# A change to a kernel

A Trainium2 kernel in Tile. Each change is traced through the code before it is run; then its result is given, and at the end why.

## The inputs

The reference program's inputs, by name, type and shape:

~~~text
x: float32 [16, 96, 64, 64]
L0_conv_fc1_w: float32 [96, 96]
L0_conv_fc1_b: float32 [96]
L0_conv_fc1_s: float32 [96]
L0_conv_fc1_t: float32 [96]
L0_conv_ew: float32 [192, 192]
L0_conv_eb: float32 [192]
L0_conv_es: float32 [192]
L0_conv_et: float32 [192]
L0_conv_fc2_w: float32 [96, 192]
L0_conv_fc2_b: float32 [96]
L0_conv_fc2_s: float32 [96]
L0_conv_fc2_t: float32 [96]
L1_conv_ln_g: float32 [2, 96]
L1_conv_ln_b: float32 [2, 96]
L1_conv_in_w: float32 [2, 96, 384]
L1_conv_conv_w: float32 [2, 192, 4]
L1_conv_conv_b: float32 [2, 192]
L1_conv_xproj_w: float32 [2, 192, 38]
L1_conv_dt_w: float32 [2, 6, 192]
L1_conv_dt_b: float32 [2, 192]
L1_conv_A_log: float32 [2, 192, 16]
L1_conv_Dp: float32 [2, 192]
L1_conv_out_w: float32 [2, 192, 96]
L1_conv_gp_w: float32 [96, 96]
L1_conv_gp_b: float32 [96]
L1_conv_fus_w: float32 [96, 192]
L1_conv_fus_b: float32 [96]
L1_conv_bn_g: float32 [96]
L1_conv_bn_b: float32 [96]
~~~

## The kernel

This version passes the check below.

~~~python
from collections import deque
from contextlib import ExitStack
from functools import partial
import concourse.bass as bass
import concourse.tile as tile
from concourse import mybir
from concourse.masks import make_identity
from concourse._compat import with_exitstack
F32 = mybir.dt.float32
U16 = mybir.dt.uint16
AF = mybir.ActivationFunctionType
ALU = mybir.AluOpType
AX = mybir.AxisListType
PSUM = bass.MemoryType.PSUM
DRAM = bass.MemoryType.DRAM
@with_exitstack
def tile_conv_knn_mamba(ctx: ExitStack, tc: tile.TileContext, w: dict, out: bass.AP):
    nc = tc.nc
    x = w["x"]
    NB, C, H, W = x.shape
    L = H * W
    WS = 8
    NN = WS * WS
    K = 9
    KO = K - 1
    NQ = H // WS
    NW = W // WS
    NP = NW // 2
    Q = 512
    QH = Q // 2
    QJ = Q // 128
    O = w["L0_conv_ew"].shape[1]
    NS = w["L1_conv_A_log"].shape[2]
    R = w["L1_conv_dt_w"].shape[1]
    D = w["L1_conv_dt_w"].shape[2]
    NL = w["L1_conv_ln_g"].shape[0]
    NT = w["L1_conv_conv_w"].shape[1]
    HALO = NT - 1
    CB = 64
    NB3 = D // CB
    NPR = NS // 2
    EPS = 1e-5
    assert C == 96 and O == 2 * C and D == 2 * C and WS * W == Q and D == 128 + CB and NN == CB
    const = ctx.enter_context(tc.tile_pool(name="const", bufs=1))
    dram1 = ctx.enter_context(tc.tile_pool(name="dram1", bufs=1, space=DRAM))
    dram = ctx.enter_context(tc.tile_pool(name="dram", bufs=3, space=DRAM))
    ident = const.tile([128, 128], F32, name="ident")
    make_identity(nc, ident)
    cmat = const.tile([C, C], F32, name="cmat")
    nc.vector.tensor_scalar(cmat, ident[:C, :C], -1.0 / C, None, ALU.add)
    node = const.tile([NN, 1], F32, name="node")
    nc.gpsimd.iota(node, pattern=[[0, 1]], base=0, channel_multiplier=1, allow_small_or_imprecise_dtypes=True)
    neg1 = const.tile([128, 1], F32, name="neg1")
    nc.vector.memset(neg1, -1.0)
    eps_t = const.tile([128, 1], F32, name="eps_t")
    nc.vector.memset(eps_t, EPS)
    NOH = 2
    ohs = []
    for i in range(NOH):
        oh = const.tile([128, 2, NN, KO], F32, name=f"oh{i}")
        for j in range(2):
            nc.vector.tensor_copy(
                oh[NN:128, j], ident[NN:128, NN:128].unsqueeze(2).to_broadcast([NN, NN, KO])
            )
        ohs.append(oh)
    NHS = 2
    own = const.tile([NN + 1, NN], F32, name="own")
    nc.vector.memset(own, -0.5)
    nc.vector.tensor_copy(own[:NN], ident[:NN, :NN])
    hss = []
    for i in range(NHS):
        hs = const.tile([NN + 1, NW, NN], F32, name=f"hs{i}")
        nc.vector.tensor_scalar(hs[:NN], ident[:NN, :NN].unsqueeze(1).to_broadcast([NN, NW, NN]), -1e30, None, ALU.mult)
        hss.append(hs)
    def load(name, shape, src):
        t = const.tile(shape, F32, name=name)
        nc.sync.dma_start(out=t, in_=src)
        return t
    def column(name, key, n=1):
        src = w[key].rearrange("(n p o) -> p n o", n=n, o=1)
        return load(name, [C, n, 1], src)
    def compact(name, src):
        t = const.tile([128, 2], F32, name=name)
        src = src.rearrange("(p o) -> p o", o=1)
        nc.sync.dma_start(out=t[:, 0:1], in_=src[:128])
        for h in range(2):
            nc.sync.dma_start(out=t[h * CB : (h + 1) * CB, 1:2], in_=src[128:])
        return t
    def rows(name, src, n):
        t = const.tile([128, 3, n], F32, name=name)
        nc.vector.memset(t, 0.0)
        nc.sync.dma_start(out=t[:, 0, :], in_=src[:128])
        for h in range(2):
            nc.sync.dma_start(out=t[h * CB : (h + 1) * CB, 1 + h, :], in_=src[128:])
        return t
    fc1T = load("fc1T", [C, C], w["L0_conv_fc1_w"])
    fc1_b, fc1_s, fc1_t = (column(f"fc1_{k}", f"L0_conv_fc1_{k}") for k in "bst")
    ewT = load("ewT", [C, 2, O], w["L0_conv_ew"].rearrange("(j p) o -> p j o", p=C))
    e_b, e_s, e_t = (compact(f"e{k}", w[f"L0_conv_e{k}"]) for k in "bst")
    fc2T = rows("fc2T", w["L0_conv_fc2_w"], C)
    fc2_b, fc2_s, fc2_t = (column(f"fc2_{k}", f"L0_conv_fc2_{k}") for k in "bst")
    srow = load("fc2_srow", [128, C], w["L0_conv_fc2_s"].unsqueeze(0).to_broadcast([128, C]))
    nc.vector.tensor_tensor(fc2T, fc2T, srow.unsqueeze(1).to_broadcast([128, 3, C]), ALU.mult)
    for bb, ss, tt in ((fc1_b, fc1_s, fc1_t), (e_b, e_s, e_t), (fc2_b, fc2_s, fc2_t)):
        nc.vector.tensor_tensor(bb, bb, ss, ALU.mult)
        nc.vector.tensor_tensor(bb, bb, tt, ALU.add)
    ewd = const.tile([C, O], F32, name="ewd")
    nc.vector.tensor_tensor(ewd, ewT[:, 0, :], ewT[:, 1, :], ALU.subtract)
    ew1 = ewT[:, 0, :]
    ew2 = ewT[:, 1, :]
    dup = ident.rearrange("p (h c) -> p h c", h=2)
    fold = const.tile([128, CB], F32, name="fold")
    nc.vector.tensor_tensor(fold, dup[:, 0], dup[:, 1], ALU.add)
    bsel = const.tile([R + 2 * NS + 1, NPR, 128], F32, name="bsel")
    nc.vector.tensor_copy(
        bsel.rearrange("k p (h c) -> k (p h) c", h=2),
        ident[: R + 2 * NS + 1, R : R + NS].unsqueeze(2).to_broadcast([R + 2 * NS + 1, NS, CB]),
    )
    ones_c = const.tile([C, 1], F32, name="ones_c")
    nc.vector.memset(ones_c, 1.0)
    mhalf = const.tile([128, QJ], F32, name="mhalf")
    nc.vector.memset(mhalf, -0.5)
    NHN = 2
    hns = []
    for i in range(NHN):
        t = const.tile([C + 1, HALO + Q], F32, name=f"hn{i}")
        nc.vector.memset(t, 1.0)
        hns.append(t)
    dbls = []
    for i in range(2):
        t = const.tile([R + 2 * NS + 1, Q], F32, name=f"dbl{i}")
        nc.vector.memset(t, 1.0)
        dbls.append(t)
    conv_in, z_in, conv_b, xproj, dt_w, a_neg, dp_diag, out_w = ([] for _ in range(8))
    with tc.tile_pool(name="setup", bufs=2) as sp, tc.tile_pool(name="setup_ps", bufs=2, space=PSUM) as spp:
        for i in range(NL):
            iw = sp.tile([C, 2 * D], F32, tag="iw", name=f"in_w{i}")
            nc.sync.dma_start(out=iw, in_=w["L1_conv_in_w"][i])
            g = sp.tile([C, 1], F32, tag="g", name=f"g{i}")
            nc.sync.dma_start(out=g, in_=w["L1_conv_ln_g"][i].rearrange("(p o) -> p o", o=1))
            lb = sp.tile([C, C + 1], F32, tag="lb", name=f"lb{i}")
            nc.vector.memset(lb, 0.0)
            nc.sync.dma_start(out=lb[:, C : C + 1], in_=w["L1_conv_ln_b"][i].rearrange("(p o) -> p o", o=1))
            gw = sp.tile([C, 2 * D], F32, tag="gw", name=f"gw{i}")
            nc.vector.tensor_scalar(gw, iw, g, None, ALU.mult)
            cm = sp.tile([C, C + 1], F32, tag="cm", name=f"cm{i}")
            nc.vector.memset(cm, 0.0)
            nc.vector.tensor_copy(cm[:, :C], cmat)
            pb = spp.tile([C + 1, 2 * D], F32, tag="pb", name=f"pb{i}")
            nc.tensor.matmul(pb, lhsT=cm, rhs=gw, start=True, stop=False)
            nc.tensor.matmul(pb, lhsT=lb, rhs=iw, start=False, stop=True)
            wz = const.tile([C + 1, D], F32, name=f"z_in{i}")
            nc.vector.tensor_copy(wz, pb[:, D:])
            z_in.append(wz)
            cw = sp.tile([C + 1, NT, D], F32, tag="cw", name=f"cw{i}")
            nc.sync.dma_start(
                out=cw.rearrange("p k d -> p (k d)"),
                in_=w["L1_conv_conv_w"][i].rearrange("k d -> (k d)").unsqueeze(0).to_broadcast([C + 1, NT * D]),
            )
            wc = const.tile([C + 1, NT, D], F32, name=f"conv_in{i}")
            nc.vector.tensor_tensor(wc, cw, pb[:, :D].unsqueeze(1).to_broadcast([C + 1, NT, D]), ALU.mult)
            conv_in.append(wc)
            conv_b.append(compact(f"conv_b{i}", w["L1_conv_conv_b"][i]))
            xproj.append(rows(f"xproj{i}", w["L1_conv_xproj_w"][i], R + 2 * NS))
            out_w.append(rows(f"out_w{i}", w["L1_conv_out_w"][i], C))
            dw = const.tile([R + 2 * NS + 1, D], F32, name=f"dt_w{i}")
            nc.vector.memset(dw, 0.0)
            nc.sync.dma_start(out=dw[:R], in_=w["L1_conv_dt_w"][i])
            nc.sync.dma_start(out=dw[R + 2 * NS :], in_=w["L1_conv_dt_b"][i].rearrange("(o d) -> o d", o=1))
            dt_w.append(dw)
            an = const.tile([128, NB3, NPR], F32, name=f"a{i}")
            for k in range(NB3):
                for h in range(2):
                    nc.sync.dma_start(
                        out=an[h * CB : (h + 1) * CB, k, :],
                        in_=w["L1_conv_A_log"][i].rearrange("(k c) (n h) -> h k c n", c=CB, h=2)[h, k],
                    )
            nc.scalar.activation(an, an, AF.Exp)
            nc.vector.tensor_scalar(an, an, -1.0, None, ALU.mult)
            a_neg.append(an)
            dp = compact(f"dp{i}", w["L1_conv_Dp"][i])
            dd = const.tile([128, 2, 128], F32, name=f"dp_diag{i}")
            for j in range(2):
                nc.vector.tensor_scalar(dd[:, j, :], ident, dp[:, j : j + 1], None, ALU.mult)
            dp_diag.append(dd)
    gpT = load("gpT", [C, C], w["L1_conv_gp_w"])
    gp_b = column("gp_b", "L1_conv_gp_b")
    fusT = load("fusT", [C, 2, C], w["L1_conv_fus_w"].rearrange("(j p) o -> p j o", p=C))
    fus_b = column("fus_b", "L1_conv_fus_b")
    bn_g = column("bn_g", "L1_conv_bn_g")
    bn_b = column("bn_b", "L1_conv_bn_b")
    stats = const.tile([C, NB * NQ, nc.vector.BN_STATS_DIM], F32, name="stats")
    x1_d = [dram1.tile([C, L], F32, name=f"x1_d{b}") for b in range(NB)]
    o_d = [dram1.tile([C, L], F32, name=f"o_d{b}") for b in range(NB)]
    main = ExitStack()
    pr = main.enter_context(tc.tile_pool(name="ring", bufs=2))
    pb = main.enter_context(tc.tile_pool(name="ps_b", bufs=1, space=PSUM))
    pd = main.enter_context(tc.tile_pool(name="ps_d", bufs=3, space=PSUM))
    py = main.enter_context(tc.tile_pool(name="ps_y", bufs=1, space=PSUM))
    pm = main.enter_context(tc.tile_pool(name="ps_m", bufs=2, space=PSUM))
    seqs = {}
    between = deque()
    NDA = 12
    TABLE = object()
    means = {}
    gcs = {}
    NSEQ = 13
    def half(h):
        return slice(h * CB, (h + 1) * CB)
    def by_pixel(src, name):
        ps = pm.tile([128, QJ], F32, tag="mm", name=name)
        for j in range(QJ):
            nc.tensor.matmul(
                ps[:, j : j + 1],
                lhsT=src.rearrange("c (p j) -> c j p", j=QJ)[:, j, :],
                rhs=ones_c,
                start=True,
                stop=True,
            )
        return ps
    nodes_of = {}
    chosen_of = {}
    def nearest(b, q):
        nm = f"{b}_{q}"
        xr = pr.tile([C, Q], F32, tag="seq", name=f"x_{nm}", bufs=NSEQ)
        seqs[b, q] = xr
        nc.sync.dma_start(out=xr, in_=x[b].rearrange("c h w -> c (h w)")[:, bass.ts(q, Q)])
        yield
        yield
        pf = pm.tile([C, Q], F32, tag="mm", name=f"pf_{nm}")
        nc.tensor.matmul(pf, lhsT=fc1T, rhs=xr, start=True, stop=True)
        y = pr.tile([C, Q], F32, tag="y0", name=f"y_{nm}")
        nodes_of[b, q] = y
        nc.scalar.activation(
            y.rearrange("p (w r c) -> p r w c", w=NW, r=WS),
            pf.rearrange("p (r w c) -> p r w c", r=WS, w=NW),
            AF.Identity,
            bias=fc1_b[:, 0, :],
            scale=fc1_s[:, 0, :],
        )
        yield
        sq = pr.tile([C, Q], F32, tag="sq", name=f"sq_{nm}")
        nc.gpsimd.tensor_tensor(sq, y, y, ALU.mult)
        yield
        ps = by_pixel(sq, f"ss_{nm}")
        r4 = pr.tile([128, 3, QJ], F32, tag="r4", name=f"r4_{nm}")
        nc.vector.tensor_scalar(r4[:, 0], ps, 1e-24, None, ALU.max)
        nc.vector.tensor_copy(r4[:, 1], ps)
        yield
        nc.gpsimd.tensor_tensor(r4[:, 0], r4[:, 0], mhalf, ALU.pow)
        nc.gpsimd.tensor_tensor(r4[:, 1], r4[:, 1], r4[:, 0], ALU.mult)
        nc.gpsimd.tensor_tensor(r4[:, 1], r4[:, 1], r4[:, 0], ALU.mult)
        yield
        r4_d = dram.tile([2, Q], F32, tag="r4_d", name=f"r4d_{nm}")
        nc.sync.dma_start(out=r4_d.rearrange("t (p j) -> p t j", j=QJ), in_=r4[:, 0:2])
        rn = pr.tile([C, Q], F32, tag="rs", name=f"rn_{nm}")
        nc.sync.dma_start(out=rn, in_=r4_d[0:1, :].to_broadcast([C, Q]))
        hs = hss[(b * NQ + q) % NHS]
        nc.sync.dma_start(out=hs[NN : NN + 1].rearrange("o w j -> o (w j)"), in_=r4_d[1:2, :])
        yield
        yield
        xn = pr.tile([C, Q], F32, tag="xn", name=f"xn_{nm}", bufs=1)
        nc.gpsimd.tensor_tensor(xn, y, rn, ALU.mult)
        yield
        sc = pm.tile([128, NP, NN], F32, tag="mm", name=f"sc_{nm}")
        hs4 = hs.rearrange("k (p h) j -> k p h j", h=2)
        for h in range(2):
            nc.tensor.matmul(sc[half(h)], lhsT=own, rhs=hs4[:, :, h, :], start=True, stop=False)
            for p in range(NP):
                nodes = xn[:, bass.ts(2 * p + h, NN)]
                nc.tensor.matmul(sc[half(h), p, :], lhsT=nodes, rhs=nodes, start=False, stop=(p == NP - 1))
        scs = pr.tile([128, NP, NN], F32, tag="scs", name=f"scs_{nm}", bufs=1)
        nc.scalar.copy(scs, sc)
        yield
        idx = pr.tile([128, NP, KO], U16, tag="idx", name=f"idx_{nm}")
        for p in range(NP):
            m1 = pr.tile([128, KO], F32, tag="m1", name=f"m1_{nm}_{p}")
            nc.vector.max(m1, scs[:, p, :])
            nc.vector.max_index(idx[:, p, :], m1, scs[:, p, :])
            if p % 2:
                yield
        idx_d = dram.tile([NP, 128, KO], U16, tag="idx_d", name=f"idxd_{nm}")
        nc.sync.dma_start(out=idx_d.rearrange("p i k -> i p k"), in_=idx)
        chosen_of[b, q] = idx_d
    def edges(b, q):
        nm = f"{b}_{q}"
        y = nodes_of.pop((b, q))
        idx_d = chosen_of.pop((b, q))
        hqa = pr.tile([128, Q], F32, tag="hqa", name=f"hqa_{nm}", bufs=1)
        hqb = pr.tile([128, QH], F32, tag="hqb", name=f"hqb_{nm}", bufs=1)
        hqa4 = hqa.rearrange("p (r w c) -> p w r c", r=WS, w=NW)
        hqb4 = hqb.rearrange("p (r w c) -> p w r c", r=WS, w=NP)
        for hf in range(2):
            idb = pr.tile([NN, NP, NN * KO], U16, tag="idb", name=f"idb_{nm}_{hf}", bufs=1)
            nc.sync.dma_start(
                out=idb.rearrange("j w n -> j (w n)"),
                in_=idx_d.rearrange("(s p) i k -> s (p i k)", s=2)[hf : hf + 1].to_broadcast([NN, NP * NN * KO]),
            )
            yield
            yield
            vus = []
            for p in range(2):
                oh = ohs[p]
                used = pr.tile([NN, 1], F32, tag="used", name=f"used_{nm}_{hf}_{p}")
                nc.vector.tensor_scalar(
                    oh[0:NN].rearrange("j w i k -> j w (i k)"),
                    idb[:, 2 * p : 2 * p + 2, :],
                    node,
                    0.0,
                    ALU.is_equal,
                    ALU.add,
                    accum_out=used,
                )
                pv = pm.tile([128, 2, O], F32, tag="mm", name=f"pv_{nm}_{hf}_{p}")
                for h in range(2):
                    nodes = y[:, bass.ts(4 * hf + 2 * p + h, NN)]
                    nc.tensor.matmul(pv[0:NN, h, :], lhsT=nodes, rhs=ew2, start=True, stop=True)
                    nc.tensor.matmul(pv[NN:128, h, :], lhsT=nodes, rhs=ewd, start=True, stop=True)
                vu = pr.tile([128, 2, O], F32, tag="vu", name=f"vu_{nm}_{hf}_{p}")
                nc.scalar.copy(vu, pv)
                vus.append(vu)
                yield
            for p in range(2):
                ohw = [ohs[p][:, h].rearrange("j i k -> j (i k)") for h in range(2)]
                for part in range(3):
                    t = pm.tile([128, Q], F32, tag="mm", name=f"t_{nm}_{hf}_{p}_{part}")
                    if part < 2:
                        nc.tensor.matmul(t, lhsT=vus[p][:, part, :128], rhs=ohw[part], start=True, stop=True)
                    else:
                        for h in range(2):
                            nc.tensor.matmul(
                                t[half(h)], lhsT=vus[p][:, h, 128:], rhs=ohw[h], start=True, stop=True
                            )
                    g = pr.tile([128, Q], F32, tag="da", name=f"g_{nm}_{hf}_{p}_{part}", bufs=NDA)
                    j = part // 2
                    nc.scalar.activation(g, t, AF.Gelu, bias=e_b[:, j : j + 1], scale=e_s[:, j : j + 1])
                    w2 = 2 * hf + p
                    between.append(
                        partial(
                            nc.vector.tensor_reduce,
                            hqb4[:, w2] if part == 2 else hqa4[:, 2 * w2 + part],
                            g.rearrange("p (r c k) -> p r c k", r=WS, k=KO),
                            AX.X,
                            ALU.max,
                        )
                    )
                if p == 0:
                    yield TABLE
            if hf == 0:
                t = pm.tile([128, Q], F32, tag="mm", name=f"ta_{nm}")
                nc.tensor.matmul(t, lhsT=ew1[:, :128], rhs=y, start=True, stop=True)
                sa = pr.tile([128, Q], F32, tag="sa", name=f"sa_{nm}", bufs=1)
                nc.scalar.activation(
                    sa.rearrange("p (r w c) -> p r w c", r=WS, w=NW),
                    t.rearrange("p (w r c) -> p r w c", r=WS, w=NW),
                    AF.Gelu,
                    bias=e_b[:, 0:1],
                    scale=e_s[:, 0:1],
                )
                t = pm.tile([128, QH], F32, tag="mm", name=f"tb_{nm}")
                y4 = y.rearrange("c (p h i) -> c h p i", h=2, i=NN)
                for h in range(2):
                    nc.tensor.matmul(t[half(h)], lhsT=ew1[:, 128:], rhs=y4[:, h], start=True, stop=True)
                sb = pr.tile([128, QH], F32, tag="sb", name=f"sb_{nm}", bufs=1)
                nc.scalar.activation(
                    sb.rearrange("p (r w c) -> p r w c", r=WS, w=NP),
                    t.rearrange("p (w r c) -> p r w c", r=WS, w=NP),
                    AF.Gelu,
                    bias=e_b[:, 1:2],
                    scale=e_s[:, 1:2],
                )
            nc.scalar.preload_act_table_set("natural_log_exp_and_others")
            yield
            if hf == 0:
                yield
                yield
        yield
        yield
        nc.vector.tensor_tensor(hqa, hqa, sa, ALU.max)
        nc.vector.tensor_tensor(hqb, hqb, sb, ALU.max)
        yield
        pf = pm.tile([C, Q], F32, tag="mm", name=f"pf2_{nm}")
        nc.tensor.matmul(pf, lhsT=fc2T[:, 0, :], rhs=hqa, start=True, stop=False)
        pf4 = pf.rearrange("o (r p h c) -> o h r p c", r=WS, h=2, c=WS)
        for h in range(2):
            nc.tensor.matmul(
                pf4[:, h],
                lhsT=fc2T[:, 1 + h, :],
                rhs=hqb.rearrange("k (r p c) -> k r p c", r=WS, c=WS),
                start=False,
                stop=(h == 1),
            )
        yield
        xr = seqs[b, q]
        nc.vector.scalar_tensor_tensor(xr, pf, fc2_b[:, 0, :], xr, ALU.add, ALU.add)
        nc.sync.dma_start(out=x1_d[b][:, bass.ts(q, Q)], in_=xr)
        if q == 0:
            means[b] = pr.tile([C, NQ], F32, tag="mean", name=f"mean_{b}")
        nc.vector.reduce_sum(means[b][:, q : q + 1], xr, AX.X)
        yield
    def pooled(b):
        mean = pr.tile([C, 1], F32, tag="mean1", name=f"mean1_{b}")
        nc.vector.reduce_sum(mean, means.pop(b), AX.X)
        yield
        pg = pm.tile([C, 1], F32, tag="mm", name=f"pg_{b}")
        nc.tensor.matmul(pg, lhsT=gpT, rhs=mean, start=True, stop=True)
        gp = pr.tile([C, 1], F32, tag="gp", name=f"gp_{b}")
        nc.scalar.activation(gp, pg, AF.Relu, bias=gp_b[:, 0, :], scale=1.0 / L)
        yield
        pg2 = pm.tile([C, 1], F32, tag="mm", name=f"pg2_{b}")
        nc.tensor.matmul(pg2, lhsT=fusT[:, 1, :], rhs=gp, start=True, stop=True)
        gc = pr.tile([C, 1], F32, tag="gc", name=f"gc_{b}")
        nc.vector.tensor_tensor(gc, pg2, fus_b[:, 0, :], ALU.add)
        gcs[b] = gc
    items = [(b, i, k) for b in range(NB) for i in range(NL) for k in range(NQ)]
    NI = len(items)
    made = {}
    def norm(n):
        b, i, k = items[n]
        nm = f"{b}_{i}_{k}"
        seq = seqs[b, k]
        hn = hns[n % NHN]
        if k == 0:
            nc.gpsimd.memset(hn[:, :HALO], 0.0)
        else:
            nc.gpsimd.tensor_copy(hn[:, :HALO], hns[(n - 1) % NHN][:, Q:])
        pc = pm.tile([C, Q], F32, tag="mm", name=f"pc_{nm}")
        nc.tensor.matmul(pc, lhsT=cmat, rhs=seq, start=True, stop=True)
        sq = pr.tile([C, Q], F32, tag="sq", name=f"sqv_{nm}")
        nc.scalar.activation(sq, pc, AF.Square)
        yield
        pv = by_pixel(sq, f"pvar_{nm}")
        v4 = pr.tile([128, QJ], F32, tag="v4", name=f"v4_{nm}")
        nc.vector.tensor_scalar(v4, pv, 1.0 / C, EPS, ALU.mult, ALU.add)
        yield
        nc.gpsimd.tensor_tensor(v4, v4, mhalf, ALU.pow)
        yield
        rs_d = dram.tile([128, QJ], F32, tag="rs_d", name=f"rsd_{nm}")
        nc.sync.dma_start(out=rs_d, in_=v4)
        rs = pr.tile([C, Q], F32, tag="rs", name=f"rs_{nm}")
        nc.sync.dma_start(out=rs, in_=rs_d.rearrange("p j -> (p j)").unsqueeze(0).to_broadcast([C, Q]))
        yield
        yield
        nc.gpsimd.tensor_tensor(hn[:C, HALO:], seq, rs, ALU.mult)
    def prelude(n):
        b, i, k = items[n]
        nm = f"{b}_{i}_{k}"
        hn = hns[n % NHN]
        xc = pr.tile([128, Q + QH], F32, tag="xc", name=f"xc_{nm}")
        z = pr.tile([128, Q + QH], F32, tag="z", name=f"z_{nm}", bufs=3)
        def project(wt, taps, part, out, bias):
            ps = pm.tile([128, QH if part else Q], F32, tag="mm", name=f"pj{part}_{nm}_{taps}")
            for t in range(taps):
                off = HALO + 1 - taps + t
                if part == 0:
                    nc.tensor.matmul(
                        ps, lhsT=wt[:, t, :128], rhs=hn[:, off : off + Q], start=(t == 0), stop=(t == taps - 1)
                    )
                    continue
                for h in range(2):
                    nc.tensor.matmul(
                        ps[half(h)],
                        lhsT=wt[:, t, 128:],
                        rhs=hn[:, off + h * QH : off + (h + 1) * QH],
                        start=(t == 0),
                        stop=(t == taps - 1),
                    )
            nc.scalar.activation(out[:, Q:] if part else out[:, :Q], ps, AF.Silu, bias=bias)
        project(conv_in[i], NT, 0, xc, conv_b[i][:, 0:1])
        yield TABLE
        project(conv_in[i], NT, 1, xc, conv_b[i][:, 1:2])
        for part in range(2):
            project(z_in[i].unsqueeze(1), 1, part, z, 0.0)
        nc.scalar.preload_act_table_set("natural_log_exp_and_others")
        yield
        yield
        dbl = dbls[n % 2]
        ps = pm.tile([R + 2 * NS, Q], F32, tag="mm", name=f"pd_{nm}")
        nc.tensor.matmul(ps, lhsT=xproj[i][:, 0, :], rhs=xc[:, :Q], start=True, stop=False)
        for h in range(2):
            nc.tensor.matmul(
                ps[:, bass.ts(h, QH)], lhsT=xproj[i][:, 1 + h, :], rhs=xc[:, Q:], start=False, stop=(h == 1)
            )
        nc.scalar.copy(dbl[: R + 2 * NS], ps)
        yield
        c_d = dram.tile([NS, Q], F32, tag="c_d", name=f"cd_{nm}")
        nc.sync.dma_start(out=c_d, in_=dbl[R + NS : R + 2 * NS, :])
        e = pr.tile([128, Q + QH], F32, tag="e", name=f"e_{nm}", bufs=1)
        rl = pr.tile([128, Q + QH], F32, tag="rl", name=f"rl_{nm}", bufs=1)
        va = pm.tile([128, Q], F32, tag="mm", name=f"pdta_{nm}")
        nc.tensor.matmul(va, lhsT=dt_w[i][:, :128], rhs=dbl, start=True, stop=True)
        vb = pm.tile([128, QH], F32, tag="mm", name=f"pdtb_{nm}")
        for h in range(2):
            nc.tensor.matmul(
                vb[half(h)], lhsT=dt_w[i][:, 128:], rhs=dbl[:, bass.ts(h, QH)], start=True, stop=True
            )
        for v, cols in ((va, slice(0, Q)), (vb, slice(Q, Q + QH))):
            nc.scalar.activation(e[:, cols], v, AF.Abs)
            nc.scalar.activation(rl[:, cols], v, AF.Relu)
        nc.scalar.activation(e, e, AF.Exp, scale=-1.0)
        s1 = pr.tile([128, Q + QH], F32, tag="s1", name=f"s1_{nm}", bufs=1)
        nc.scalar.activation(s1, e, AF.Identity, bias=1.0)
        ln = pr.tile([128, Q + QH], F32, tag="ln", name=f"ln_{nm}", bufs=1)
        nc.scalar.activation(ln, s1, AF.Ln)
        nc.scalar.activation(s1, s1, AF.Identity, bias=neg1)
        yield
        nc.gpsimd.tensor_tensor(e, e, s1, ALU.subtract)
        nc.gpsimd.tensor_tensor(ln, ln, e, ALU.add)
        yield
        nc.gpsimd.tensor_tensor(ln, ln, rl, ALU.add)
        nc.gpsimd.tensor_tensor(s1, ln, xc, ALU.mult)
        yield
        pairs = []
        for what, src in (("delta", ln), ("u", s1)):
            t = pr.tile([128, NB3, Q], F32, tag=what, name=f"{what}_{nm}")
            for h in range(2):
                for k in range(2):
                    nc.sync.dma_start(out=t[half(h), k, :], in_=src[half(k), :Q])
                for k in range(2):
                    nc.sync.dma_start(out=t[half(h), 2, bass.ts(k, QH)], in_=src[half(k), Q:])
            pairs.append(t)
        made[n] = (xc, z, dbl, c_d, *pairs)
    def chosen(n, p):
        b, i, k = items[n]
        nm = f"{b}_{i}_{k}_{p}"
        _, _, _, c_d, delta, _ = made[n]
        ct = pr.tile([128, Q], F32, tag="ct", name=f"ct_{nm}", bufs=4)
        for h in range(2):
            nc.sync.dma_start(out=ct[half(h)], in_=c_d[2 * p + h : 2 * p + h + 1, :].to_broadcast([CB, Q]))
        das = []
        for c in range(NB3):
            da = pr.tile([128, Q], F32, tag="da", name=f"da_{nm}_{c}", bufs=NDA)
            nc.scalar.activation(da, delta[:, c, :], AF.Exp, scale=a_neg[i][:, c, p : p + 1])
            das.append(da)
        return ct, das
    def bcast(n, p):
        bt = pb.tile([128, Q], F32, tag="bt", name=f"bt_{n}_{p}")
        nc.tensor.matmul(bt, lhsT=bsel[:, p, :], rhs=made[n][2], start=True, stop=True)
        return bt
    def times_b(n, p, c, bt):
        db = pd.tile([128, Q], F32, tag="db", name=f"db_{n}_{p}_{c}")
        nc.vector.tensor_tensor(db, made[n][5][:, c, :], bt, ALU.mult)
        return db
    def folded(n, p, hb, y):
        i = items[n][1]
        xc = made[n][0]
        if p == 0:
            nc.tensor.matmul(y[0], lhsT=dp_diag[i][:, 0, :], rhs=xc[:, :Q], start=True, stop=False)
            nc.tensor.matmul(y[1], lhsT=dp_diag[i][:, 1, :], rhs=xc[:, Q:], start=True, stop=False)
        for h in range(2):
            nc.tensor.matmul(y[0][half(h)], lhsT=fold, rhs=hb[:, h, :], start=False, stop=(p == NPR - 1))
        for h in range(2):
            nc.tensor.matmul(
                y[1][half(h)], lhsT=fold, rhs=hb[:, 2, bass.ts(h, QH)], start=False, stop=(p == NPR - 1)
            )
    def gate(n, y):
        z = made[n][1]
        nc.vector.tensor_tensor(z[:, :Q], z[:, :Q], y[0], ALU.mult)
        nc.vector.tensor_tensor(z[:, Q:], z[:, Q:], y[1], ALU.mult)
    def tail(n):
        b, i, k = items[n]
        nm = f"{b}_{i}_{k}"
        seq = seqs[b, k]
        z = made[n][1]
        po = pm.tile([C, Q], F32, tag="mm", name=f"pow_{nm}")
        nc.tensor.matmul(po, lhsT=out_w[i][:, 0, :], rhs=z[:, :Q], start=True, stop=False)
        for h in range(2):
            nc.tensor.matmul(
                po[:, bass.ts(h, QH)], lhsT=out_w[i][:, 1 + h, :], rhs=z[:, Q:], start=False, stop=(h == 1)
            )
        nc.vector.tensor_tensor(seq, seq, po, ALU.add)
        del made[n]
        if i == NL - 1:
            yield
            po = pm.tile([C, Q], F32, tag="mm", name=f"po_{nm}")
            nc.tensor.matmul(po, lhsT=fusT[:, 0, :], rhs=seq, start=True, stop=True)
            o = pr.tile([C, Q], F32, tag="o", name=f"o_{nm}", bufs=1)
            nc.scalar.activation(o, po, AF.Identity, bias=gcs[b])
            yield
            nc.vector.bn_stats(stats[:, b * NQ + k, :], o)
            nc.sync.dma_start(out=o_d[b][:, bass.ts(k, Q)], in_=o)
    def drain(*several):
        several = list(several)
        while several:
            several = [g for g in several if next(g, several) is not several]
            while between:
                between.popleft()()
    main.enter_context(tc.manual_schedule())
    drain(nearest(0, 0))
    for q in range(NQ):
        drain(*([nearest(0, q + 1)] if q + 1 < NQ else []), edges(0, q))
    for n in range(3):
        drain(norm(n))
        if n < 2:
            drain(prelude(n))
    AHEAD = 2
    order = [(n, p) for n in range(NI) for p in range(NPR)]
    coming = deque(order)
    soon = {}
    def ahead():
        if coming:
            t = coming.popleft()
            soon[t] = chosen(*t)
    for _ in range(AHEAD):
        ahead()
    bt = bcast(*order[0])
    first = times_b(*order[0], 0, bt)
    ending = iter(())
    going = []
    held = False
    state = y = behind = None
    near_row = NQ
    edge_row = NQ
    for m, (n, p) in enumerate(order):
        b, i, k = items[n]
        nm = f"{b}_{i}_{k}"
        after = order[m + 1] if m + 1 < len(order) else None
        if n % 2 == 1 and p == 0 and near_row < NB * NQ:
            going.append(nearest(*divmod(near_row, NQ)))
            near_row += 1
        if n % 2 == 0 and p == 6 and edge_row < near_row:
            going.append(edges(*divmod(edge_row, NQ)))
            edge_row += 1
        if p == 0 and k == 0:
            state = pr.tile([128, NPR, NB3], F32, tag="state", name=f"state_{nm}")
        if p == 0 and i == 0 and k == 4:
            going.append(pooled(b))
        if p == 7 and n + 3 < NI:
            going.insert(0, norm(n + 3))
        if p == 5 and n + 2 < NI:
            going.insert(0, prelude(n + 2))
        ct, das = soon.pop((n, p))
        dbs = [first, times_b(n, p, 1, bt), times_b(n, p, 2, bt)]
        if after is not None:
            bt = bcast(*after)
        if p == 0 and behind is not None:
            folded(*behind, y)
        hb = pr.tile([128, NB3, Q], F32, tag="hb", name=f"hb_{nm}_{p}", bufs=3)
        for c in range(NB3):
            if c == 1 and p == 1 and n:
                gate(n - 1, y)
                ending = tail(n - 1)
            if c == 2 and after is not None:
                first = times_b(*after, 0, bt)
            nc.vector.tensor_tensor_scan(
                hb[:, c, :], das[c], dbs[c], state[:, p, c : c + 1] if k else 0.0, ALU.mult, ALU.add
            )
            if between:
                between.popleft()()
        if p > 1:
            next(ending, None)
        if not held:
            ahead()
        held = False
        still = []
        for steps in going:
            step = next(steps, going)
            held = held or step is TABLE
            if step is not going:
                still.append(steps)
        going = still
        if p and behind is not None:
            if p == 1:
                y = [
                    py.tile([128, Q], F32, tag="ya", name=f"ya_{nm}"),
                    py.tile([128, QH], F32, tag="yb", name=f"yb_{nm}"),
                ]
            folded(*behind, y)
        if k + 1 < NQ:
            nc.gpsimd.tensor_copy(state[:, p, :].unsqueeze(2), hb[:, :, Q - 1 : Q])
        nc.gpsimd.tensor_tensor(hb, hb, ct.unsqueeze(1).to_broadcast([128, NB3, Q]), ALU.mult)
        behind = (n, p, hb)
        while not held and len(soon) < AHEAD and coming:
            ahead()
    folded(*behind, y)
    gate(NI - 1, y)
    drain(tail(NI - 1))
    main.close()
    mv = const.tile([C, nc.vector.BN_AGGR_DIM], F32, name="mv")
    nc.vector.bn_aggr(mv, stats.rearrange("p n s -> p (n s)"))
    gain = const.tile([C, 1], F32, name="gain")
    nc.scalar.activation(gain, mv[:, 1:2], AF.Sqrt, bias=eps_t[:C])
    nc.vector.reciprocal(gain, gain)
    nc.vector.tensor_tensor(gain, gain, bn_g[:, 0, :], ALU.mult)
    shift = const.tile([C, 1], F32, name="shift")
    nc.vector.tensor_tensor(shift, mv[:, 0:1], gain, ALU.mult)
    nc.vector.tensor_tensor(shift, bn_b[:, 0, :], shift, ALU.subtract)
    F = L // 2
    with tc.tile_pool(name="bn", bufs=3) as pn:
        for b in range(NB):
            for h in range(2):
                cols = bass.ts(h, F)
                o = pn.tile([C, F], F32, tag="o", name=f"bo_{b}_{h}")
                nc.sync.dma_start(out=o, in_=o_d[b][:, cols])
                r = pn.tile([C, F], F32, tag="r", name=f"br_{b}_{h}")
                nc.sync.dma_start(out=r, in_=x1_d[b][:, cols])
                nc.scalar.activation(o, o, AF.Identity, bias=shift, scale=gain)
                nc.vector.tensor_tensor(o, o, r, ALU.add)
                nc.scalar.dma_start(out=out[b].rearrange("c h w -> c (h w)")[:, cols], in_=o)
_SWAPPED = ("L1_conv_conv_w",)
_TRANSPOSED = ("L0_conv_fc1_w", "L0_conv_ew", "L0_conv_fc2_w", "L1_conv_gp_w", "L1_conv_fus_w")
def kernel(**inputs):
    import numpy as np
    import concourse.bacc as bacc
    from concourse.bass_utils import run_bass_kernel_spmd
    nc = bacc.Bacc("TRN2", target_bir_lowering=False, num_devices=1)
    arrays, aps = {}, {}
    for name, a in inputs.items():
        a = np.asarray(a)
        a = np.swapaxes(a, 1, 2) if name in _SWAPPED else a.T if name in _TRANSPOSED else a
        a = np.ascontiguousarray(a)
        arrays[f"in_{name}"] = a
        aps[name] = nc.dram_tensor(f"in_{name}", a.shape, mybir.dt.from_np(a.dtype), kind="ExternalInput").ap()
    out = nc.dram_tensor("out", arrays["in_x"].shape, F32, kind="ExternalOutput").ap()
    with tile.TileContext(nc) as tc:
        tile_conv_knn_mamba(tc, aps, out)
    r = run_bass_kernel_spmd(nc, [arrays], core_ids=[0])
    return r.results[0]["out"]
~~~

## The check

Each version is built for the chip and then run in the instruction-level simulator with its race detector on. The run must end, and the outputs must be finite and agree with the reference within bounds. A version can fail by a data race, a semaphore race, a deadlock, NaN or inf, wrong values, a read of memory that it has not written, or a refusal by the build. The simulator fills memory that was never written with NaN and refuses most reads of bytes that still belong to an earlier tile. Tile gives a tile its slot at its first write; tiles of one tag take their slots in the order in which the code first writes them, while other ready work may be reordered; a deadlock over slots is found when the kernel is built.

## Change 1, to the kernel above

~~~diff
--- before.py
+++ after.py
@@ -243,10 +243,10 @@
         nc.gpsimd.tensor_tensor(sq, y, y, ALU.mult)
         yield
         ps = by_pixel(sq, f"ss_{nm}")
+        yield
         r4 = pr.tile([128, 3, QJ], F32, tag="r4", name=f"r4_{nm}")
         nc.vector.tensor_scalar(r4[:, 0], ps, 1e-24, None, ALU.max)
         nc.vector.tensor_copy(r4[:, 1], ps)
-        yield
         nc.gpsimd.tensor_tensor(r4[:, 0], r4[:, 0], mhalf, ALU.pow)
         nc.gpsimd.tensor_tensor(r4[:, 1], r4[:, 1], r4[:, 0], ALU.mult)
         nc.gpsimd.tensor_tensor(r4[:, 1], r4[:, 1], r4[:, 0], ALU.mult)
@@ -257,6 +257,7 @@
         nc.sync.dma_start(out=rn, in_=r4_d[0:1, :].to_broadcast([C, Q]))
         hs = hss[(b * NQ + q) % NHS]
         nc.sync.dma_start(out=hs[NN : NN + 1].rearrange("o w j -> o (w j)"), in_=r4_d[1:2, :])
+        yield
         yield
         yield
         xn = pr.tile([C, Q], F32, tag="xn", name=f"xn_{nm}", bufs=1)
@@ -404,11 +405,13 @@
         yield
         pg = pm.tile([C, 1], F32, tag="mm", name=f"pg_{b}")
         nc.tensor.matmul(pg, lhsT=gpT, rhs=mean, start=True, stop=True)
+        yield
         gp = pr.tile([C, 1], F32, tag="gp", name=f"gp_{b}")
         nc.scalar.activation(gp, pg, AF.Relu, bias=gp_b[:, 0, :], scale=1.0 / L)
         yield
         pg2 = pm.tile([C, 1], F32, tag="mm", name=f"pg2_{b}")
         nc.tensor.matmul(pg2, lhsT=fusT[:, 1, :], rhs=gp, start=True, stop=True)
+        yield
         gc = pr.tile([C, 1], F32, tag="gc", name=f"gc_{b}")
         nc.vector.tensor_tensor(gc, pg2, fus_b[:, 0, :], ALU.add)
         gcs[b] = gc
@@ -430,9 +433,9 @@
         nc.scalar.activation(sq, pc, AF.Square)
         yield
         pv = by_pixel(sq, f"pvar_{nm}")
+        yield
         v4 = pr.tile([128, QJ], F32, tag="v4", name=f"v4_{nm}")
         nc.vector.tensor_scalar(v4, pv, 1.0 / C, EPS, ALU.mult, ALU.add)
-        yield
         nc.gpsimd.tensor_tensor(v4, v4, mhalf, ALU.pow)
         yield
         rs_d = dram.tile([128, QJ], F32, tag="rs_d", name=f"rsd_{nm}")
@@ -568,6 +571,7 @@
             nc.tensor.matmul(
                 po[:, bass.ts(h, QH)], lhsT=out_w[i][:, 1 + h, :], rhs=z[:, Q:], start=False, stop=(h == 1)
             )
+        yield
         nc.vector.tensor_tensor(seq, seq, po, ALU.add)
         del made[n]
         if i == NL - 1:
@@ -615,17 +619,17 @@
         b, i, k = items[n]
         nm = f"{b}_{i}_{k}"
         after = order[m + 1] if m + 1 < len(order) else None
-        if n % 2 == 1 and p == 0 and near_row < NB * NQ:
+        if n % 2 == 1 and p == 5 and near_row < NB * NQ:
             going.append(nearest(*divmod(near_row, NQ)))
             near_row += 1
-        if n % 2 == 0 and p == 6 and edge_row < near_row:
+        if n > 1 and n % 2 == 1 and p == 6 and edge_row < NB * NQ:
             going.append(edges(*divmod(edge_row, NQ)))
             edge_row += 1
         if p == 0 and k == 0:
             state = pr.tile([128, NPR, NB3], F32, tag="state", name=f"state_{nm}")
         if p == 0 and i == 0 and k == 4:
             going.append(pooled(b))
-        if p == 7 and n + 3 < NI:
+        if p == 3 and n + 3 < NI:
             going.insert(0, norm(n + 3))
         if p == 5 and n + 2 < NI:
             going.insert(0, prelude(n + 2))
@@ -637,28 +641,29 @@
             folded(*behind, y)
         hb = pr.tile([128, NB3, Q], F32, tag="hb", name=f"hb_{nm}_{p}", bufs=3)
         for c in range(NB3):
-            if c == 1 and p == 1 and n:
-                gate(n - 1, y)
-                ending = tail(n - 1)
+            if c == 1:
+                if p == 1 and n:
+                    gate(n - 1, y)
+                    ending = tail(n - 1)
+                if p > 1:
+                    next(ending, None)
+                if not held:
+                    ahead()
+                held = False
+                still = []
+                for steps in going:
+                    step = next(steps, going)
+                    held = held or step is TABLE
+                    if step is not going:
+                        still.append(steps)
+                going = still
             if c == 2 and after is not None:
                 first = times_b(*after, 0, bt)
             nc.vector.tensor_tensor_scan(
                 hb[:, c, :], das[c], dbs[c], state[:, p, c : c + 1] if k else 0.0, ALU.mult, ALU.add
             )
-            if between:
+            if between and p not in (0, 1):
                 between.popleft()()
-        if p > 1:
-            next(ending, None)
-        if not held:
-            ahead()
-        held = False
-        still = []
-        for steps in going:
-            step = next(steps, going)
-            held = held or step is TABLE
-            if step is not going:
-                still.append(steps)
-        going = still
         if p and behind is not None:
             if p == 1:
                 y = [
~~~

### Trace

1. The diff, hunk by hunk.
- `nearest`: the yield moves between `by_pixel` (tag "mm") and its Vector reads into `r4`. One yield is added before `xn`.
- `pooled`: a yield falls between the `pg` matmul and `gp`, and another between the `pg2` matmul and `gc`. Both are "mm".
- `norm`: the yield moves between `by_pixel` ("mm") and `v4`.
- `tail`: a yield is added between the first `po` matmuls ("mm") and the add into `seq`.
- Main loop launches: `nearest` moves to odd n, p=5. `edges` moves to odd n above 1, p=6. `norm(n+3)` moves to p=3.
- Main loop body: tail step, `ahead` and generator steps move into c==1, before the scan of c=1. `between` is not popped at p 0 and 1.

2. Shapes. `WS * W == Q` gives W=64, NW=8 and NP=4. The tests `p == 7` and `k == 4` fit NPR=8 and NQ=8. With H=64, two layers and 16 images there are NI=256 items. Write m=8n+p.

3. Is `chosen_of` filled before `edges` pops it? `nearest` now has 13 yields before `idx_d`, so it finishes 13 iterations after launch. Launch at (1,5) is m=13, giving m=26. `edges` for that row starts at (3,6), m=30. The distance is the same for every later row, so this closes with four iterations to spare.

4. Is x1 ready for the last row of image 1? `edges` of row 15 starts at (17,6), m=142. Its yields are 8 for hf=0, 6 for hf=1, then 2, 1 and 1, so `xr` and the mean column are written at segment 18, m=160, which is (20,0). `pooled(1)` is appended at (20,0), behind `edges` in `going`, so its `means.pop` comes after that write. `norm(23)` starts at (20,3). Both hold, the first within the same round.

5. Is `hn` overwritten early? `norm(n+3)` at (n,3) rewrites the buffer of item n+1, whose `prelude` read it at (n-1,5) and (n-1,6). The halo source is item n+2, whose final multiply is segment 5 of a norm started at (n-1,3), hence (n,0). `prelude(n+2)` reads at (n,5). All three close.

6. Rings. "rs": `rn` lives from (n+1,3) to (n+1,6) and norm's `rs` from p=6 to the next p=0, so two slots suffice. "y0": a row's last read is `edges` segment 11, 28 iterations after its `nearest` launch. The second later row writes y after 34. "seq": row 13 is loaded at (11,5), while row 0's last use is `tail(8)` at (9,4). "z": item n+2 writes at (n,6), after `tail(n-1)` read its slot at (n,2). These close.

7. `soon` and TABLE. `prelude` yields TABLE at p=5 and `edges` at p=2, never in adjacent iterations. With AHEAD=2, one held round leaves the next key present. For "da", the peak at (n+1,2) is 9 plus 3 `g` tiles, exactly NDA=12. The six reduces are popped 2, 3 and 1 at p=2, 3 and 4, so skipping p 0 and 1 leaves nothing behind. Closed.

8. Tag "mm" has two slots (`pm` with `bufs=2`), and four tiles now stay live across a yield. Can two be held while a third tile's reader stands ahead of theirs? Taken per item:
- `tail`'s `po`: from p=2 to 3.
- `norm`'s `pv`: from 4 to 5.
- `nearest`'s `ps`: from 1 to 2 on even n.
- `pooled`'s `pg`: from 1 to 2 when i=0 and k=4.
- `pooled`'s `pg2`: from 3 to 4.

9. The overlap to trace is n=4. `edges(1,0)` was appended at (3,6), so segments 0 to 3 run at (3,6), (3,7), (4,0) and (4,1). `pooled(0)` is appended at (4,0), behind it. It sums the means at (4,0) and at (4,1) writes `pg`, then yields. `nearest(1,1)`, launched at (3,5), wrote its `ps` at (4,1) as well. Both slots are held at the end of (4,1).

10. Iteration (4,2), c==1. `next(ending, None)` runs first, as `ending` was set at (4,1). `tail(3)` segment 0 writes `po`, which must wait for a slot. `nearest` next emits its Vector reads of `ps`. Ahead of them stand scans, products on a `bt` already issued and the `is_equal` step of `edges`, so `ps` is freed and `po` takes that slot. The slots now hold `pg` and `po`, neither read yet.

11. Still in (4,2), `edges` stands before `pooled` in `going`. It is at segment 4 (four yields passed), so it issues `t = pm.tile([128, Q], F32, tag="mm", ...)`, its matmul, and `nc.scalar.activation(g, t, AF.Gelu, ...)`. The matmul of `t` needs `pg` or `po` released.

12. Who releases `pg`? `nc.scalar.activation(gp, pg, AF.Relu, ...)`, in `pooled`'s next step, after the Gelus on the ScalarE queue. The Trainium skill's PSUM page says ScalarE and VectorE queues are strict FIFO. The Gelu waits for `t`, so `gp` cannot run.

13. Who releases `po`? `nc.vector.tensor_tensor(seq, seq, po, ALU.add)`, now behind the new yield, at (4,3) c==1. Before it on VectorE, at the end of c=1 in (4,2), `between.popleft()()` issues the reduce of the first `g`, since p=2 is not in (0,1). That reduce waits for the Gelu, hence for `t`.

14. Could order be relaxed? The section runs under `tc.manual_schedule()`, whose body is not printed; its name and the code's explicit interleaving point to code order on each engine. Slots are in any case claimed in the order of first writes: `pg`, `po`, `t`. Before the change, `pg` with `gp`, and `po` with its add, were in one step, so neither stayed unread across another generator's step.

15. The other overlaps, briefly. At an ordinary even n, `po` alone is held while `edges` rotates its `t` tiles through the other slot, which progresses. At n=20 `edges` row 15 is past its `t` tiles at (20,0), but `edges(2,0)`, appended at (19,6), issues its own as `edges(1,0)` does at n=4. The n=4 collision does not need `ps`.

16. Forecast: data order and ring reuse elsewhere hold. At (4,2) the wait `t` → release of `pg` or `po` → ScalarE or VectorE work queued behind `t`'s own readers closes a cycle over the two "mm" slots. With code order kept it is met on every run, and the build should report it as a deadlock before any value is computed.

Verdict before the run: it deadlocks (chance of passing: 7 in 100).

### Result

The version deadlocked.

~~~text
DeadlockException: Deadlock detected!
Tile t_1_0_0_0_0_3407 (needed by I-3408, InstMatmult from kernel.py::329) is waiting for a slot of tag 'mm' of pool 'ps_m' (bufs=2); all of that tag's slots are held by pg_0_3362, pow_0_0_3_3386.
Tile ct_0_0_4_6_3511 (needed by I-3512, InstDMACopy from kernel.py::532) is waiting for a slot of tag 'ct' of pool 'ring' (bufs=4); all of that tag's slots are held by ct_0_0_4_2_3276, ct_0_0_4_3_3320, ct_0_0_4_4_3390, ct_0_0_4_5_3493.
If the tiles on a line above must be live at the same time, raise bufs= for their tag or give some of them another tag.
  line 720, in kernel: with tile.TileContext(nc) as tc:
~~~

## Trying a fix

Steps 9 to 13 found this fault: `t_1_0_0_0_0_3407` lacks an "mm" slot, with both (`bufs=2`) held by `pg_0_3362` and `pow_0_0_3_3386`. The `ct_0_0_4_6_3511` line is likely a consequence. Reading `pg` in its own step frees it; the yield before `gp` is the line undone.

~~~diff
--- before.py
+++ after.py
@@ -406,5 +406,4 @@
         pg = pm.tile([C, 1], F32, tag="mm", name=f"pg_{b}")
         nc.tensor.matmul(pg, lhsT=gpT, rhs=mean, start=True, stop=True)
-        yield
         gp = pr.tile([C, 1], F32, tag="gp", name=f"gp_{b}")
         nc.scalar.activation(gp, pg, AF.Relu, bias=gp_b[:, 0, :], scale=1.0 / L)
~~~

At (4,2) the Gelu tiles rotate through the slot that `po` does not hold. `pg2` now follows them, one iteration earlier, and waits unread beside `po`. At (4,3) the add of `po` comes before any new "mm" tile, and `norm` and `edges` use that slot until `gc` frees the other. `pf2` crosses a yield too, from odd p=7 to even p=0, but alone. A missed overlap is the remaining risk. Chance of passing: 88 in 100.

The patched version passed the check.

The run confirms that the schedule builds without the cycle and that outputs agree; the patched version was not run on a chip. The patch cures the fault for the check and adds no order beyond the first kernel's: `pg` is read in its own step again. It gives up that one separation and keeps the other moved yields, `pg2` to `gc` included. That `ct_0_0_4_6_3511` only followed stays likely.

## Why change 1 failed

The rule comes from the message: "mm" has `bufs=2`, and, under `tc.manual_schedule()`, each engine keeps code order. A tile may stay unread across a yield only if its reader is not queued behind work that needs its slot, or behind work that waits on another engine for such work. The first kernel kept the products `pg` and `po` and their readers in one step each.

On a chip. The build stops while the instructions are being ordered, so no program exists and nothing reaches a chip.

The trace in hindsight. The forecast was right, and by the real cause; steps 10 to 13 decided it. One count is false. Step 8 says "four tiles now stay live across a yield"; the change makes it five, as the step's own list shows: `po`, `pv`, `ps`, `pg` and `pg2`. `pf2` in `edges` already crossed a yield before the change. Step 14 rested on the body of `tc.manual_schedule()`, which is not printed; the result agrees with its reading of code order. Step 2 took H=64 from tests in the code; that, the two layers and the 16 images stand in the printed inputs. Step 15's claim that ordinary rounds progress agrees with the pass of the patched version.

To carry over. When a yield is put between a product and its reader in interleaved generators, list for each round the tiles of that tag still unread, and check that no reader waits, in its own queue or through another engine, for a tile that must reuse the slot it frees.
